# A change to a kernel

A Trainium2 kernel in raw Bass. Each change is traced through the code before it is run; then its result is given, and at the end why.

## The inputs

The reference program's inputs, by name, type and shape:

~~~text
L0_attn_x: float32 [2, 1024, 256]
L0_attn_Wqk: float32 [256, 256]
L0_attn_bqk: float32 [256]
L0_attn_Wv: float32 [256, 256]
L0_attn_bv: float32 [256]
L0_attn_Wu: float32 [256, 256]
L0_attn_bu: float32 [256]
L0_attn_Wo: float32 [256, 256]
L0_attn_bo: float32 [256]
L0_attn_ln_g: float32 [256]
L0_attn_ln_b: float32 [256]
L0_ffn_gate_w: float32 [8, 256]
L0_ffn_w1: float32 [8, 512, 256]
L0_ffn_w2: float32 [8, 256, 512]
L0_ffn_w3: float32 [8, 512, 256]
~~~

## The kernel

This version passes the check below. Parts that the changes do not touch are left out, as marked.

~~~python
import math
from contextlib import ExitStack
import concourse.bass as bass
from concourse import mybir
F32 = mybir.dt.float32
F16 = mybir.dt.float16
I32 = mybir.dt.int32
ALU = mybir.AluOpType
ACT = mybir.ActivationFunctionType
AX = mybir.AxisListType
P = 128
D = 256
KD = D // P
TOKENS = 2048
BATCHES = 2
TT = TOKENS // P
TB = TT // BATCHES
NP = TT // 2
HD = 16
E = 8
I = 512
IC = I // P
TOPK = 2
ST = TOPK * TOKENS // P + E - 1
PADS = ST - TOPK * TOKENS // P
WCOLS = 2 * KD * I + IC * D
W1, W3, W2 = 0, KD * I, 2 * KD * I
ROW = D + 2
AC = E + 4 * D
GATE, WU, WQ, WO = 0, E, E + D, E + 3 * D
SCALE = 64.0
K_SCALE = SCALE
V_SCALE = 2.0 * SCALE
KV_SCALE = 1.0 / K_SCALE
EPS = 1e-5
BIG = 1e30
CH = 4
NEWTON = 3
RSQRT_OPS = 2 + 3 * NEWTON
def build(nc, x, wattn, wexp, params, bias_rows, out):
    ctx = ExitStack()
    with ctx:
        def sb(name, shape, dt=F32):
            return ctx.enter_context(nc.sbuf_tensor(name, shape, dt))
        def psum(name):
            return ctx.enter_context(nc.psum_tensor(name, [P, 512], F32))
        def sem(name):
            return ctx.enter_context(nc.semaphore(name))
        def view(base, start, shape, dt=F32):
            n = 1
            for s in shape:
                n *= s
            words = n if dt != F16 else n // 2
            v = base[:, start:start + words]
            if dt != F32:
                v = v.bitcast(dt)
            if len(shape) == 2:
                v = v.rearrange("p (a b) -> p a b", b=shape[1])
            if len(shape) == 3:
                v = v.rearrange("p (a b c) -> p a b c", b=shape[1], c=shape[2])
            return v
        regions = sb("regions", [P, (E + 2) * WCOLS])
        w16 = regions[:, 0:E * WCOLS].bitcast(F16).rearrange("p (e h c) -> p e h c", e=E, h=2)
        attn32 = view(regions, 9 * WCOLS, [KD * AC])
        wa16 = sb("wa16", [P, 2, KD * AC], F16)
        area = sb("area", [P, TT * D])
# ... lines 67 to 81 left out
        before = sb("before", [P, E, E])
# ... lines 83 to 87 left out
        rstd = sb("rstd", [P, TT])
        m16 = sb("m16", [P, TT, E], F16)
        slot = sb("slot", [P, TOPK, TT], I32)
        gap_in = sb("gap_in", [P, TT])
        gate2 = sb("gate2", [P, TT])
        warm = sb("warm", [P, 1])
        padslot = sb("padslot", [P, PADS], I32)
        tile_expert = sb("tile_expert", [P, ST], I32)
        kv16 = sb("kv16", [P, BATCHES, 2, KD * P], F16)
        kvm = sb("kvm", [P, KD, P])
        log_scale = sb("log_scale", [P, 1])
        newton = sb("newton", [P, 2, TT])
        shift = sb("shift", [P, TT])
        kv32 = [view(area, 512 * r, [2 * D]) for r in range(CH)]
        krow = view(area, 2048, [CH, 2 * D], F16)
        vrow = view(area, 3072, [CH, 2 * D], F16)
        n32 = view(area, 512, [2, D])
        n16 = view(area, 1024, [2, 2 * D], F16)
        yT = view(area, 1536, [KD, 2 * P])
        z32 = view(area, 2048, [KD * 2 * P])
        z16 = view(area, 2560, [2, KD * 2 * P], F16)
        fin = view(area, 3072, [2, D])
        stats2 = view(area, 3584, [2, 6])
        mv2 = view(area, 3600, [2, 2])
        rstd2 = view(area, 3608, [2])
        stage = regions[:, E * WCOLS:(E + 2) * WCOLS]
        xg = [view(stage, 256 * r, [2 * KD, P], F16) for r in range(4)]
        meta = [view(stage, 1024 + 4 * r, [2]) for r in range(4)]
        s32 = [view(stage, 1040 + 512 * r, [I]) for r in range(2)]
        h32 = [view(stage, 2064 + 512 * r, [I]) for r in range(2)]
        h16 = [view(stage, 3088 + 512 * r, [2, I], F16) for r in range(2)]
        ysb = [view(stage, 4112 + 256 * r, [D]) for r in range(2)]
# ... lines 120 to 122 left out
        ps_qv, ps_kv = bank[2:4] + bank[6:8], bank[4:6]
# ... lines 124 to 127 left out
        slots = nc.dram_tensor("slots", [ST * P, ROW], F32, kind="Internal").ap()
# ... lines 129 to 144 left out
        w_scaled = sem("w_scaled")
        w_lo_pool = sem("w_lo_pool")
# ... lines 147 to 161 left out
        mask_ready = sem("mask_ready")
        ranks_done = sem("ranks_done")
        gate_ready = sem("gate_ready")
        slot_ready = sem("slot_ready")
        scattered1 = [sem(f"scattered1_{g}") for g in range(TT // CH)]
        pads_scattered = sem("pads_scattered")
        gate2_placed = sem("gate2_placed")
        scattered2 = sem("scattered2")
        base_written = sem("base_written")
        qv_done = sem("qv_done")
        exps_ready = sem("exps_ready")
        kv32_ready = sem("kv32_ready")
        kvh_ready = sem("kvh_ready")
        kvl_ready = sem("kvl_ready")
        kT_done = sem("kT_done")
        kv_mm = sem("kv_mm")
        kvm_ready = sem("kvm_ready")
        kv_hi = sem("kv_hi")
        kv_ready = sem("kv_ready")
        xg_loaded = [sem(f"xg_loaded{r}") for r in range(4)]
        meta_loaded = [sem(f"meta_loaded{r}") for r in range(4)]
        hT_done = [sem(f"hT_done{r}") for r in range(2)]
        a_done = sem("a_done")
        b_done = sem("b_done")
        s_ready = sem("s_ready")
        h_ready = sem("h_ready")
# ... lines 188 to 211 left out
        def wait(eng, semaphore, value):
            if not (isinstance(value, int) and value <= 0):
                eng.wait_ge(semaphore, value)
        def hold(eng, semaphore, value):
            eng.wait_ge(semaphore, value)
            eng.sem_inc(held, 1)
# ... lines 218 to 222 left out
        def loops(make):
            make(0, 0)
            return [(1, NP // BATCHES, 0), (NP // BATCHES, NP, 1)]
        block = ctx.enter_context(nc.Block())
        @block.sync
        def _(sp):
            sp.dma_start(view(area, 0, [CH, D]), x_tiles[:, 0:CH, :]).then_inc(x_first, 16)
            sp.dma_start(qv_bias[:], bias_rows[0:2 * D].unsqueeze(0)).then_inc(qv_bias_loaded, 16)
            sp.dma_start(view(area, CH * D, [TT - CH, D]), x_tiles[:, CH:TT, :]).then_inc(x_rest, 16)
            sp.dma_start(attn32, wattn).then_inc(attn_loaded, 16)
            sp.dma_start(par[:], params).then_inc(bias_loaded, 16)
            sp.dma_start(o_bias[:], bias_rows[2 * D:3 * D].partition_broadcast(P)).then_inc(bias_loaded, 16)
            def load_expert(e):
                sp.dma_start(regions[:, (e + 2) * WCOLS:(e + 3) * WCOLS], wexp[e]).then_inc(raw_loaded[e], 16)
            for e in range(E - 1):
                load_expert(e)
            sp.wait_ge(attn_lo, 1 + KD)
            load_expert(E - 1)
            for g in range(TT // CH):
                sp.wait_ge(kvl_ready, 2 * CH * (g + 1))
                sp.dma_start_transpose(kT[:, CH * g:CH * (g + 1), :, :].rearrange("p t c i -> p (t c) i"),
                                       krow[:, :, :].rearrange("p t d -> p (t d)")).then_inc(kT_done, 16)
                if g == 0:
                    sp.dma_start(out[0:TOKENS, :], x).then_inc(base_written, 16)
                    sp.wait_ge(consts_ready, 1)
                    sp.dma_start(out[TOKENS:TOKENS + P, :], padrow[:, 0:D]).then_inc(base_written, 16)
            for g in range(TT // CH):
                sp.wait_ge(scattered1[g], 16 * CH)
            sp.wait_ge(pads_scattered, 16 * PADS)
            sp.wait_ge(scattered2, 16 * TT)
            sp.wait_ge(w_lo, E - 2)
            def load_x(t, r, first=False):
                if not first:
                    hold(sp, b_done, t - 3)
                sp.dma_start_transpose(
                    xg[r], slots16[bass.ds(t, 1), :, 0:2 * D].rearrange("a p c -> (a p) c")
                ).then_inc(xg_loaded[r], 16)
            def slot_step(t, r, first=False, more=True):
                r2 = r % 2
                hold(sp, hl_ready, t + 1)
# ... lines 263 to 279 left out
            for t in range(4 * NP, ST):
                slot_step(t, t % 4, more=t + 3 < ST)
            sp.wait_ge(y_added, 16 * ST)
            sp.wait_ge(fin_added, 16 * NP)
        @block.gpsimd
        def _(pool):
# ... lines 286 to 292 left out
            g.iota(rev[:], pattern=[[-1, E]], base=E, channel_multiplier=0,
                   allow_small_or_imprecise_dtypes=True).then_inc(pool_const, 1)
            g.iota(step128[:], pattern=[[P, TT]], base=0, channel_multiplier=0,
                   allow_small_or_imprecise_dtypes=True).then_inc(pool_const, 1)
            g.iota(tile_no[:], pattern=[[1, ST]], base=0, channel_multiplier=0,
                   allow_small_or_imprecise_dtypes=True).then_inc(pool_const, 1)
            g.iota(pad_no[:], pattern=[[P, PADS]], base=0, channel_multiplier=1,
                   allow_small_or_imprecise_dtypes=True).then_inc(pool_const, 1)
            g.iota(xrow[:, :, D:D + 1].bitcast(I32), pattern=[[P, TT], [0, 1]], base=0,
                   channel_multiplier=1).then_inc(pool_const, 1)
            pool.wait_ge(pool_const, 11)
            g.affine_select(out=ident[:], in_=ident[:], compare_op=ALU.not_equal, fill=1.0, base=0,
                            pattern=[[-1, P]], channel_multiplier=1).then_inc(pool_const, 1)
# ... lines 306 to 312 left out
            g.iota(padrow[:, D:D + 1].bitcast(I32), pattern=[[0, 1]], base=TOKENS,
                   channel_multiplier=1).then_inc(pool_const, 1)
            pool.wait_ge(pool_const, 16)
            g.affine_select(out=blocks, in_=blocks, compare_op=ALU.is_ge, fill=0.0, base=HD - 1,
                            pattern=[[HD, P // HD], [0, HD]], channel_multiplier=-1).then_inc(consts_ready, 1)
            pool.wait_ge(qv_bias_loaded, 16)
            g.tensor_scalar(qv_bias[:, 0:D], qv_bias[:, 0:D], SCALE, SCALE, ALU.mult, ALU.add
                            ).then_inc(bias_scaled, 1)
            g.tensor_scalar(qv_bias[:, D:2 * D], qv_bias[:, D:2 * D], SCALE, None, ALU.mult
                            ).then_inc(bias_scaled, 1)
            pool.wait_ge(bias_hi, 1)
            g.tensor_tensor(qv_bias16[:, 1, :], qv_bias[:], qv_bias16[:, 0, :], ALU.subtract
                            ).then_inc(bias_lo, 1)
            for t in range(TT):
                pool.wait_ge(xh_ready, t + 1)
                g.tensor_tensor(xrow16[:, t, D:2 * D], xn32[:, t, :], xrow16[:, t, 0:D],
                                ALU.subtract).then_inc(xl_ready, 1)
            pool.wait_ge(w_scaled, 1)
            g.tensor_tensor(w16[:, 0, 1, :], regions[:, 2 * WCOLS:3 * WCOLS], w16[:, 0, 0, :],
                            ALU.subtract).then_inc(w_lo_pool, 1)
            def scatter(index, row):
                return g.indirect_dma_start(slots, bass.IndirectOffsetOnAxis(ap=index, axis=0), row, None)
            pool.wait_ge(slot_ready, 1)
            pool.wait_ge(xl_ready, TT)
            pool.wait_ge(gate_ready, 2)
            for t in range(TT):
                scatter(slot[:, 0, t:t + 1], xrow[:, t, :]).then_inc(scattered1[t // CH], 16)
            pool.wait_ge(slot_ready, 2)
            for c in range(PADS):
                scatter(padslot[:, c:c + 1], padrow[:]).then_inc(pads_scattered, 16)
            for c in range(TT // CH):
                pool.wait_ge(scattered1[c], 16 * CH)
                g.tensor_copy(xrow[:, CH * c:CH * (c + 1), D + 1:D + 2],
                              gate2[:, CH * c:CH * (c + 1)].unsqueeze(2)).then_inc(gate2_placed, 1)
                pool.wait_ge(gate2_placed, c + 1)
                for t in range(CH * c, CH * (c + 1)):
                    scatter(slot[:, 1, t:t + 1], xrow[:, t, :]).then_inc(scattered2, 16)
            def add_expert(t, r, r2):
                hold(pool, y_ready, t + 1)
                g.indirect_dma_start(out, bass.IndirectOffsetOnAxis(ap=meta[r][:, 0:1].bitcast(I32), axis=0),
                                     ysb[r2], None, compute_op=ALU.add).then_inc(y_added, 16)
                pool.wait_ge(y_added, 16 * (t + 1))
            def add_attention(p):
                hold(pool, fin_ready, p + 1)
                g.dma_start(out_pairs[:, bass.ds(p, 1), :, :].rearrange("p a j d -> p (a j) d"), fin,
                            accum_op=ALU.add).then_inc(fin_added, 16)
                pool.wait_ge(fin_added, 16 * (p + 1))
            def step(p, b):
                for r in range(4):
                    add_expert(4 * p + r, r, r % 2)
                add_attention(p)
            pool.wait_ge(base_written, 32)
            for lo, hi, b in loops(step):
                with pool.Fori(lo, hi) as p:
# ... lines 367 to 370 left out
        def _(act):
# ... lines 372 to 374 left out
            act.wait_ge(bias_scaled, 2)
            a.activation(qv_bias16[:, 0, :], qv_bias[:], ACT.Copy).then_inc(bias_hi, 1)
            def x_hi(t):
                act.wait_ge(xn_ready, t + 1)
                a.activation(xrow16[:, t, 0:D], xn32[:, t, :], ACT.Copy).then_inc(xh_ready, 1)
            def xT_out(t):
                act.wait_ge(x_turned, t + 1)
                a.activation(xT[:, t, :, :].rearrange("p c i -> p (c i)"), ps_x[t % CH][:],
                             ACT.Copy).then_inc(xT_act, 1)
            for t in range(CH):
                x_hi(t)
            for t in range(CH):
                xT_out(t)
            act.wait_ge(attn_loaded, 16)
            a.activation(wa16[:, 0, :], attn32, ACT.Copy, scale=SCALE).then_inc(attn_hi, 1)
            x_hi(CH)
            x_hi(CH + 1)
            x_hi(CH + 2)
            for t in range(CH, TT, 2):
                for more in (t + 3, t + 4):
                    if more < TT:
                        x_hi(more)
                xT_out(t)
            def raw(e):
                return regions[:, (e + 2) * WCOLS:(e + 3) * WCOLS]
            def hi(e):
                act.wait_ge(raw_loaded[e], 16)
                a.activation(w16[:, e, 0, :], raw(e), ACT.Copy, scale=SCALE).then_inc(w_hi, 1)
            hi(0)
            act.wait_ge(w_hi, 1)
            a.activation(raw(0), raw(0), ACT.Copy, scale=SCALE).then_inc(w_scaled, 1)
            act.wait_ge(gap_ready, 1)
            a.activation(gate2[:], gap_in[:], ACT.Exp, scale=1.0 / SCALE).then_inc(gexp_ready, 1)
            hi(1)
            def exps(i, first=False):
                for r in range(CH):
                    t = CH * i + r
                    act.wait_ge(qv_done, t + 1)
                    if not first:
                        act.wait_ge(kvl_ready, 2 * (t + 1 - CH))
                    a.activation(kv32[r][:, 0:D], ps_qv[r][:, 0:D], ACT.Exp, bias=log_scale[:, 0:1],
                                 scale=1.0 / SCALE).then_inc(exps_ready, 1)
                    a.activation(kv32[r][:, D:2 * D], ps_qv[r][:, D:2 * D], ACT.Tanh, scale=0.5 / SCALE
                                 ).then_inc(exps_ready, 1)
            def halves(i, first=False):
                if not first:
                    act.wait_ge(kT_done, 16 * i)
                for r in range(CH):
                    t = CH * i + r
                    act.wait_ge(kv32_ready, 2 * (t + 1))
                    if not first:
                        act.wait_ge(kv_mm, t + 1 - CH)
                    a.activation(krow[:, r, 0:D], kv32[r][:, 0:D], ACT.Copy, bias=-SCALE
                                 ).then_inc(kvh_ready, 1)
                    a.activation(vrow[:, r, 0:D], kv32[r][:, D:2 * D], ACT.Copy
                                 ).then_inc(kvh_ready, 1)
            def kv_halves(b):
                act.wait_ge(kvm_ready, 2 * (b + 1))
                a.activation(kv16[:, b, 0, :], kvm[:, :, :].rearrange("p c d -> p (c d)"), ACT.Copy
                             ).then_inc(kv_hi, 1)
            def u_out(p):
                act.wait_ge(u_done, p + 1)
                if p == 0:
                    act.wait_ge(bias_loaded, 32)
                for c in range(KD):
                    a.activation(uT[:, (p * KD + c) * 2 * P:(p * KD + c + 1) * 2 * P],
                                 ps_u[p % 2][:, c * 2 * P:(c + 1) * 2 * P], ACT.Identity,
                                 bias=par[:, 0, c:c + 1], scale=1.0 / SCALE).then_inc(uT_ready, 1)
            exps(0, first=True)
            act.wait_ge(w_lo_pool, 1)
            hi(2)
            halves(0, first=True)
            act.wait_ge(w_lo, 1)
            hi(3)
            exps(1)
            act.wait_ge(w_lo, 2)
            hi(4)
            u_out(0)
            u_out(1)
            halves(1)
            act.wait_ge(w_lo, 3)
            hi(5)
            exps(2)
            act.wait_ge(w_lo, 4)
            hi(6)
            u_out(2)
            u_out(3)
            halves(2)
            kv_halves(0)
            exps(3)
            act.wait_ge(w_lo, 5)
            hi(7)
            halves(3)
            for p in range(NP // 2, NP):
                u_out(p)
            a.activation(warm[:], log_scale[:], ACT.Silu).then_inc(warm_done, 1)
            kv_halves(1)
            def silu(t, r2):
                act.wait_ge(a_done, t + 1)
                wait(act, h_ready, t - 1)
                a.activation(s32[r2], ps_a[r2][:], ACT.Silu, scale=1.0 / SCALE).then_inc(s_ready, 1)
            def h_hi(t, r2, visit2):
                act.wait_ge(h_ready, t + 1)
                wait(act, hT_done[r2], 16 * visit2)
                a.activation(h16[r2][:, 0, :], h32[r2], ACT.Copy).then_inc(hh_ready, 1)
            def y_out(t, r, r2, visit):
                act.wait_ge(y_done, t + 1)
                act.wait_ge(meta_loaded[r], 16 * (visit + 1))
                wait(act, y_added, 16 * (t - 1))
                a.activation(ysb[r2], ps_y[r2][:, 0:D], ACT.Copy, scale=meta[r][:, 1:2]
                             ).then_inc(y_ready, 1)
            def u_gates(p):
                pair = uT[:, bass.ds(p * KD * 2 * P, KD * 2 * P)]
                if isinstance(p, int) and p == 0:
                    act.wait_ge(uT_ready, KD * NP)
                a.activation(pair, pair, ACT.Silu).then_inc(gates_ready, 1)
            def n_hi(p):
                act.wait_ge(n_ready, 2 * (p + 1))
                wait(act, nT_done, p)
                a.activation(n16[:, :, 0:D], n32, ACT.Copy).then_inc(nh_ready, 1)
            def y_norm(p):
                act.wait_ge(nT_done, p + 1)
                wait(act, z_ready, p)
                for c in range(KD):
                    a.activation(yT[:, c, :], ps_c0[:, c * 2 * P:(c + 1) * 2 * P], ACT.Identity,
                                 bias=par[:, 2, c:c + 1], scale=par[:, 1, c:c + 1]).then_inc(yT_ready, 1)
            def z_hi(p):
                act.wait_ge(z_ready, p + 1)
                wait(act, f_done, p)
                a.activation(z16[:, 0, :], z32, ACT.Copy).then_inc(zh_ready, 1)
            def step(p, b):
                t = 4 * p
# ... lines 507 to 536 left out
        def _(dve):
            v = nc.vector
            v.memset(log_scale[:], math.log(SCALE) - 1.0).then_inc(log_scale_set, 1)
            def rsqrt(y, var, ve, sq, eps, done, call):
                n = [RSQRT_OPS * call]
                def link(instruction):
                    n[0] = n[0] + 1
                    instruction.then_inc(done, 1)
                    dve.wait_ge(done, n[0])
# ... lines 546 to 552 left out
            def norm(t0, n, call):
                for t in range(t0, t0 + n):
                    v.bn_stats(stats[:, t, :], area[:, t * D:(t + 1) * D]).then_inc(st_done, 1)
                for t in range(t0, t0 + n):
                    dve.wait_ge(st_done, t + 1)
                    v.bn_aggr(mv[:, t, :], stats[:, t, :]).then_inc(mv_done, 1)
                dve.wait_ge(mv_done, t0 + n)
                rsqrt(rstd[:, t0:t0 + n], mv[:, t0:t0 + n, 1:2].rearrange("p t a -> p (t a)"),
                      newton[:, 0, t0:t0 + n], newton[:, 1, t0:t0 + n], EPS, rstd_done, call)
                v.scalar_tensor_tensor(shift[:, t0:t0 + n], mv[:, t0:t0 + n, 0:1].rearrange("p t a -> p (t a)"),
                                       -1.0, rstd[:, t0:t0 + n], ALU.mult, ALU.mult).then_inc(shift_ready, 1)
            def rows(t0, n):
                for t in range(t0, t0 + n):
                    v.tensor_scalar(xn32[:, t, :], area[:, t * D:(t + 1) * D], rstd[:, t:t + 1], shift[:, t:t + 1],
                                    ALU.mult, ALU.add).then_inc(xn_ready, 1)
            def attn_part(chunks, c0, c1):
                def cols(u):
                    return u.rearrange("p (k c) -> p k c", c=AC)[:, chunks, c0:c1]
                v.scalar_tensor_tensor(cols(wa16[:, 1, :]), cols(attn32), SCALE, cols(wa16[:, 0, :]),
                                       ALU.mult, ALU.subtract).then_inc(attn_lo, 1)
            dve.wait_ge(x_first, 16)
            norm(0, CH, 0)
# ... lines 575 to 589 left out
            def expert_lo(e):
                dve.wait_ge(w_hi, e + 1)
                v.scalar_tensor_tensor(w16[:, e, 1, :], regions[:, (e + 2) * WCOLS:(e + 3) * WCOLS], SCALE,
                                       w16[:, e, 0, :], ALU.mult, ALU.subtract).then_inc(w_lo, 1)
            at = [TT * D // 2]
            def tmp(shape):
                n = 1
                for s in shape:
                    n *= s
                at[0] += n
                return view(area, at[0] - n, shape)
            count = [0]
            def chain(instruction):
                count[0] += 1
                instruction.then_inc(route_step, 1)
                dve.wait_ge(route_step, count[0])
# ... lines 606 to 617 left out
            def per_tile(u):
                return u.unsqueeze(2).broadcast_to([P, TT, E])
            def per_expert(u):
                return u.unsqueeze(1).broadcast_to([P, TT, E])
# ... lines 622 to 630 left out
            chain(v.tensor_reduce(second, sc2, AX.X, ALU.max))
            v.tensor_tensor(gap_in[:], second, first, ALU.subtract).then_inc(gap_ready, 1)
            chain(v.tensor_tensor(hit2, sc2, per_tile(second), ALU.is_equal))
            chain(v.tensor_tensor(pick, hit2, per_expert(rev[:]), ALU.mult))
            chain(v.tensor_reduce(i2, pick, AX.X, ALU.max))
            chain(v.tensor_tensor(hit2, per_expert(rev[:]), per_tile(i2), ALU.is_equal))
            v.tensor_tensor(m16[:], hit1, hit2, ALU.add).then_inc(mask_ready, 1)
            dve.wait_ge(ranks_done, 1)
            total = ps_route[:, TT * E:TT * E + E]
# ... lines 640 to 663 left out
            chain(v.tensor_reduce(padn, padf, AX.X, ALU.add))
            v.tensor_tensor(padslot[:], padn, pad_no[:], ALU.add).then_inc(slot_ready, 1)
            chain(v.tensor_tensor(end, base, tiles, ALU.add))
            chain(v.tensor_tensor(expf, end[:, 0:E - 1].unsqueeze(1).broadcast_to([P, ST, E - 1]),
                                  tile_no[:].unsqueeze(2).broadcast_to([P, ST, E - 1]), ALU.is_le))
            chain(v.tensor_reduce(expn, expf, AX.X, ALU.add))
            v.tensor_copy(tile_expert[:], expn).then_inc(slot_ready, 1)
            def kv_maps(i):
                for r in range(CH):
                    t = CH * i + r
                    dve.wait_ge(exps_ready, 2 * (t + 1))
                    v.scalar_tensor_tensor(kv32[r][:, 0:D], kv32[r][:, 0:D], SCALE, ps_qv[r][:, 0:D],
                                           ALU.min, ALU.max).then_inc(kv32_ready, 1)
                    v.scalar_tensor_tensor(kv32[r][:, D:2 * D], kv32[r][:, D:2 * D], 1.0,
                                           ps_qv[r][:, D:2 * D], ALU.add, ALU.mult).then_inc(kv32_ready, 1)
            def kv_rows_lo(i):
                for r in range(CH):
                    t = CH * i + r
                    dve.wait_ge(kvh_ready, 2 * (t + 1))
                    v.scalar_tensor_tensor(krow[:, r, D:2 * D], kv32[r][:, 0:D], -SCALE,
                                           krow[:, r, 0:D], ALU.add, ALU.subtract).then_inc(kvl_ready, 1)
                    v.tensor_tensor(vrow[:, r, D:2 * D], kv32[r][:, D:2 * D],
                                    vrow[:, r, 0:D], ALU.subtract).then_inc(kvl_ready, 1)
            def kv_blocks(b):
                dve.wait_ge(kv_mm, TB * (b + 1))
                if b > 0:
                    dve.wait_ge(kv_ready, b)
                for c in range(KD):
                    v.tensor_tensor(kvm[:, c, :], ps_kv[c][:, 0:P], kv_mask[:], ALU.mult
                                    ).then_inc(kvm_ready, 1)
            def kv_lo(b):
                dve.wait_ge(kv_hi, b + 1)
                v.tensor_tensor(kv16[:, b, 1, :], kvm[:, :, :].rearrange("p c d -> p (c d)"),
                                kv16[:, b, 0, :], ALU.subtract).then_inc(kv_ready, 1)
            kv_maps(0)
            expert_lo(1)
            kv_rows_lo(0)
            expert_lo(2)
            kv_maps(1)
            expert_lo(3)
            kv_rows_lo(1)
            expert_lo(4)
            kv_maps(2)
            kv_blocks(0)
            expert_lo(5)
            kv_rows_lo(2)
            kv_lo(0)
            expert_lo(6)
            kv_maps(3)
            kv_rows_lo(3)
            expert_lo(7)
            kv_blocks(1)
            kv_lo(1)
            def h_mul(t, r2):
                dve.wait_ge(b_done, t + 1)
                dve.wait_ge(s_ready, t + 1)
                wait(dve, hh_ready, t - 1)
                v.scalar_tensor_tensor(h32[r2], ps_b[r2][:], 1.0 / SCALE, s32[r2],
                                       ALU.mult, ALU.mult).then_inc(h_ready, 1)
            def h_lo(t, r2):
                dve.wait_ge(hh_ready, t + 1)
                v.tensor_tensor(h16[r2][:, 1, :], h32[r2], h16[r2][:, 0, :], ALU.subtract
                                ).then_inc(hl_ready, 1)
            def center(p):
# ... lines 728 to 736 left out
                for j in range(2):
                    v.tensor_scalar(n32[:, j, :], ps_c1[:, j * D:(j + 1) * D], mv2[:, j, 0:1],
                                    rstd2[:, j:j + 1], ALU.subtract, ALU.mult).then_inc(n_ready, 1)
            def n_lo(p):
                dve.wait_ge(nh_ready, p + 1)
                v.tensor_tensor(n16[:, :, D:2 * D], n32, n16[:, :, 0:D], ALU.subtract
                                ).then_inc(nl_ready, 1)
            def z_mul(p):
                dve.wait_ge(yT_ready, 2 * (p + 1))
                dve.wait_ge(gates_ready, p + 1)
                v.tensor_tensor(z32, yT[:, :, :].rearrange("p c t -> p (c t)"),
                                uT[:, bass.ds(p * KD * 2 * P, KD * 2 * P)], ALU.mult).then_inc(z_ready, 1)
            def z_lo(p):
                dve.wait_ge(zh_ready, p + 1)
                v.tensor_tensor(z16[:, 1, :], z32, z16[:, 0, :], ALU.subtract).then_inc(zl_ready, 1)
            def finish(p):
                dve.wait_ge(f_done, p + 1)
                wait(dve, fin_added, 16 * p)
                v.scalar_tensor_tensor(fin, ps_c1[:, :].rearrange("p (j d) -> p j d", d=D), 1.0 / SCALE,
                                       o_bias[:].unsqueeze(1).broadcast_to([P, 2, D]),
                                       ALU.mult, ALU.add).then_inc(fin_ready, 1)
            def step(p, b):
                t = 4 * p
# ... lines 760 to 781 left out
        def _(pe):
            mm = nc.tensor.matmul
            PASSES = ((0, 0), (0, 1), (1, 0))
            def turn_x(t):
                pe.wait_ge(xl_ready, t + 1)
                if t >= CH:
                    wait_xT(t - CH)
                for c in range(2 * KD):
                    last = mm(ps_x[t % CH][:, c * P:(c + 1) * P], xrow16[:, t, c * P:(c + 1) * P], ident[:],
                              start=True, stop=True)
                last.then_inc(x_turned, 1)
            def wait_xT(t):
                if t > CH and t % 2 == 1:
                    pe.wait_ge(xT_dve, (t - CH + 1) // 2)
                else:
                    pe.wait_ge(xT_act, t + 1 if t < CH else CH + (t - CH) // 2 + 1)
            def score(t):
                wait_xT(t)
                for k in range(KD):
                    for n, (w, d) in enumerate(PASSES):
                        last = mm(ps_gate[:, t * E:(t + 1) * E], xT[:, t, KD * d + k, :],
                                  wa16[:, w, k * AC + GATE:k * AC + GATE + E],
                                  start=(k == 0 and n == 0), stop=(k == KD - 1 and n == 2))
                last.then_inc(scores_done, 1)
            pe.wait_ge(consts_ready, 1)
            for t in range(TT):
                turn_x(t)
                if t == CH + 2:
                    pe.wait_ge(attn_lo, 1)
                if t >= CH + 2:
                    score(t - CH - 2)
            for t in range(TT - CH - 2, TT):
                score(t)
            def qv(t):
                r = t % CH
                wait(pe, kv32_ready, 2 * (t + 1 - CH))
                for n in range(2):
                    mm(ps_qv[r][:], ones[0:1, :], qv_bias16[:, n, :], start=(n == 0), stop=False)
                for k in range(KD):
                    for n, (w, d) in enumerate(PASSES):
                        last = mm(ps_qv[r][:], xT[:, t, KD * d + k, :],
                                  wa16[:, w, k * AC + WQ:k * AC + WQ + 2 * D],
                                  start=False, stop=(k == KD - 1 and n == 2))
                last.then_inc(qv_done, 1)
            pe.wait_ge(attn_lo, 1 + KD)
            pe.wait_ge(bias_lo, 1)
            qv(0)
            pe.wait_ge(mask_ready, 1)
            mm(ps_route[:, 0:TT * E], strict[:], m16[:, :, :].rearrange("p t e -> p (t e)"),
               start=True, stop=False)
            for s in range(1, TT):
                mm(ps_route[:, s * E:TT * E], ones[:], m16[:, 0:TT - s, :].rearrange("p t e -> p (t e)"),
                   start=False, stop=(s == TT - 1))
            for s in range(TT):
                last = mm(ps_route[:, TT * E:TT * E + E], ones[:], m16[:, s, :],
                          start=(s == 0), stop=(s == TT - 1))
            last.then_inc(ranks_done, 1)
            def kv(t):
                r = t % CH
                start, stop = t % TB == 0, t % TB == TB - 1
                pe.wait_ge(kvl_ready, 2 * (t + 1))
                if t == TB:
                    pe.wait_ge(kvm_ready, KD)
                for c in range(KD):
                    for n, (w, d) in enumerate(PASSES):
                        last = mm(ps_kv[c][:, 0:P], krow[:, r, w * D + c * P:w * D + (c + 1) * P],
                                  vrow[:, r, d * D + c * P:d * D + (c + 1) * P],
                                  start=(start and n == 0), stop=(stop and n == 2), skip_group_check=True)
                last.then_inc(kv_mm, 1)
            for t in range(1, CH):
                qv(t)
            def u_proj(p):
                if p == 0:
                    pe.wait_ge(slot_ready, 3)
                if p >= 2:
                    pe.wait_ge(uT_ready, 2 * (p - 1))
                for c in range(KD):
                    for k in range(KD):
                        at = k * AC + WU + c * P
                        for n, (w, d) in enumerate(PASSES):
                            last = mm(ps_u[p % 2][:, c * 2 * P:(c + 1) * 2 * P].rearrange("p (j i) -> p j i", j=2),
                                      wa16[:, w, at:at + P], xT[:, 2 * p:2 * p + 2, KD * d + k, :],
                                      start=(k == 0 and n == 0), stop=(k == KD - 1 and n == 2))
                last.then_inc(u_done, 1)
            for g in range(TT // CH):
                if g + 1 < TT // CH:
                    for t in range(CH * (g + 1), CH * (g + 2)):
                        qv(t)
                for t in range(CH * g, CH * (g + 1)):
                    kv(t)
                u_proj(2 * g)
                u_proj(2 * g + 1)
            def expert_of(t):
                return pe.value_load(tile_expert[0:1, bass.ds(t, 1)], min_val=0, max_val=E - 1)
            def hidden(t, r, r2, visit):
                e = expert_of(t)
                pe.wait_ge(xg_loaded[r], 16 * (visit + 1))
                for bank_, col, done, taken in ((ps_a[r2], W1, a_done, s_ready), (ps_b[r2], W3, b_done, h_ready)):
                    wait(pe, taken, t - 1)
                    for k in range(KD):
                        at = col + k * I
                        for n, (w, d) in enumerate(PASSES):
                            last = mm(bank_[:], xg[r][:, KD * d + k, :],
                                      w16[:, bass.ds(e, 1), w, at:at + I].rearrange("p a c -> p (a c)"),
                                      start=(k == 0 and n == 0), stop=(k == KD - 1 and n == 2))
                    last.then_inc(done, 1)
            def down(t, r2, visit2):
                e = expert_of(t)
                pe.wait_ge(hT_done[r2], 16 * (visit2 + 1))
                wait(pe, y_ready, t - 1)
                for c in range(IC):
                    at = W2 + c * D
                    for n, (w, d) in enumerate(PASSES):
                        last = mm(ps_y[r2][:, 0:D], hT[r2][:, IC * d + c, :],
                                  w16[:, bass.ds(e, 1), w, at:at + D].rearrange("p a c -> p (a c)"),
                                  start=(c == 0 and n == 0), stop=(c == IC - 1 and n == 2))
                last.then_inc(y_done, 1)
            def q_kv(p, b):
                wait(pe, fin_ready, p)
                for j in range(2):
                    for c in range(KD):
                        for n, (w, d) in enumerate(PASSES):
                            last = mm(ps_c1[:, j * D + c * P:j * D + (c + 1) * P],
                                      kT[:, bass.ds(2 * p + j, 1), KD * d + c, :].rearrange("p a i -> p (a i)"),
                                      kv16[:, b, w, c * P:(c + 1) * P],
                                      start=(n == 0), stop=(n == 2))
                last.then_inc(o_done, 1)
            def turn(p):
                pe.wait_ge(nl_ready, p + 1)
                wait(pe, yT_ready, 2 * p)
                for c in range(KD):
                    for j in range(2):
                        for w in range(2):
                            last = mm(ps_c0[:, c * 2 * P + j * P:c * 2 * P + (j + 1) * P],
                                      n16[:, j, w * D + c * P:w * D + (c + 1) * P], ident[:],
                                      start=(w == 0), stop=(w == 1))
                last.then_inc(nT_done, 1)
            def project(p):
                pe.wait_ge(zl_ready, p + 1)
                for j in range(2):
                    for c in range(KD):
                        at = c * AC + WO
                        for n, (w, d) in enumerate(PASSES):
                            last = mm(ps_c1[:, j * D:(j + 1) * D],
                                      z16[:, d, c * 2 * P + j * P:c * 2 * P + (j + 1) * P],
                                      wa16[:, w, at:at + D],
                                      start=(c == 0 and n == 0), stop=(c == KD - 1 and n == 2))
                last.then_inc(f_done, 1)
            def step(p, b):
                t = 4 * p
# ... lines 932 to 935 left out
                else:
                    pe.wait_ge(kT_done, 16 * (TT // CH))
                    pe.wait_ge(kv_ready, BATCHES)
                q_kv(p, b)
                hidden(t + 1, 1, 1, p)
                if rest:
                    down(t - 1, 1, 2 * p - 1)
                hidden(t + 2, 2, 0, p)
                down(t, 0, 2 * p)
                if rest:
                    turn(p)
                hidden(t + 3, 3, 1, p)
                if not rest:
                    turn(p)
                down(t + 1, 1, 2 * p)
                project(p)
            pe.wait_ge(slot_ready, 3)
            pe.wait_ge(w_lo_pool, 1)
            pe.wait_ge(w_lo, E - 1)
            pe.wait_ge(uT_ready, 2 * NP)
            for lo, hi, b in loops(step):
                with pe.Fori(lo, hi) as p:
                    step(p, b)
            for t in range(4 * NP, ST):
                hidden(t, t % 4, t % 2, t // 4)
                down(t - 2, t % 2, (t - 2) // 2)
            for t in range(ST - 2, ST):
                down(t, t % 2, t // 2)
def kernel(**inputs):
    import numpy as np
    import concourse.bacc as bacc
    from concourse.bass_utils import run_bass_kernel_spmd
    def get(name):
        return np.ascontiguousarray(inputs["L0_" + name])
# ... lines 970 to 973 left out
    def chunks(w):
        e, k, m = w.shape
        return w.reshape(e, k // P, P, m).transpose(0, 2, 1, 3).reshape(e, P, k // P * m)
# ... lines 977 to 984 left out
    args = [nc.dram_tensor(n, a.shape, mybir.dt.from_np(a.dtype), kind="ExternalInput").ap()
            for n, a in arrays.items()]
    out = nc.dram_tensor("out", (TOKENS + P, D), F32, kind="ExternalOutput").ap()
# ... lines 988 to 991 left out
~~~

## The check

Each version is built for the chip and then run in the instruction-level simulator with its race detector on. The run must end, and the outputs must be finite and agree with the reference within bounds. A version can fail by a data race, a semaphore race, a deadlock, NaN or inf, wrong values, a read of memory that it has not written, or a refusal by the build. The simulator fills memory that was never written with NaN and refuses most reads of bytes that still belong to an earlier tile. The race detector takes semaphore waits and drains, with what follows from them, as order. Queue order serves between TensorE's matmuls and transposes, except in the row-tile case below; on another engine it does not order a compute instruction's write after an earlier compute instruction's read, whatever the distance. It also counts as data races, when nothing orders them, two engines on one PSUM bank and 32-partition quadrant, reads included; two matmuls from different row tiles of one tiling mode into one bank and quadrant; and two Pool instructions in which different Q7 cores both read or both write the same 16 partitions, the cores being counted from each operand's start partition. A wait on an engine's compute instruction covers its earlier compute instructions. Most reads of SBUF or PSUM bytes last written under another tensor's name are refused, padding included.

## Change 1, to the kernel above

~~~diff
--- before.py
+++ after.py
@@ -100,7 +100,6 @@
         shift = sb("shift", [P, TT])
         kv32 = [view(area, 512 * r, [2 * D]) for r in range(CH)]
         krow = view(area, 2048, [CH, 2 * D], F16)
-        vrow = view(area, 3072, [CH, 2 * D], F16)
         n32 = view(area, 512, [2, D])
         n16 = view(area, 1024, [2, 2 * D], F16)
         yT = view(area, 1536, [KD, 2 * P])
@@ -171,8 +170,8 @@
         qv_done = sem("qv_done")
         exps_ready = sem("exps_ready")
         kv32_ready = sem("kv32_ready")
-        kvh_ready = sem("kvh_ready")
-        kvl_ready = sem("kvl_ready")
+        kh_ready = sem("kh_ready")
+        kl_ready = sem("kl_ready")
         kT_done = sem("kT_done")
         kv_mm = sem("kv_mm")
         kvm_ready = sem("kvm_ready")
@@ -239,7 +238,7 @@
             sp.wait_ge(attn_lo, 1 + KD)
             load_expert(E - 1)
             for g in range(TT // CH):
-                sp.wait_ge(kvl_ready, 2 * CH * (g + 1))
+                sp.wait_ge(kl_ready, CH * (g + 1))
                 sp.dma_start_transpose(kT[:, CH * g:CH * (g + 1), :, :].rearrange("p t c i -> p (t c) i"),
                                        krow[:, :, :].rearrange("p t d -> p (t d)")).then_inc(kT_done, 16)
                 if g == 0:
@@ -327,9 +326,11 @@
                 pool.wait_ge(xh_ready, t + 1)
                 g.tensor_tensor(xrow16[:, t, D:2 * D], xn32[:, t, :], xrow16[:, t, 0:D],
                                 ALU.subtract).then_inc(xl_ready, 1)
-            pool.wait_ge(w_scaled, 1)
-            g.tensor_tensor(w16[:, 0, 1, :], regions[:, 2 * WCOLS:3 * WCOLS], w16[:, 0, 0, :],
-                            ALU.subtract).then_inc(w_lo_pool, 1)
+            for n in range(2):
+                part = slice(n * WCOLS // 2, (n + 1) * WCOLS // 2)
+                pool.wait_ge(w_scaled, n + 1)
+                g.tensor_tensor(w16[:, 0, 1, part], regions[:, 2 * WCOLS:3 * WCOLS][:, part],
+                                w16[:, 0, 0, part], ALU.subtract).then_inc(w_lo_pool, 1)
             def scatter(index, row):
                 return g.indirect_dma_start(slots, bass.IndirectOffsetOnAxis(ap=index, axis=0), row, None)
             pool.wait_ge(slot_ready, 1)
@@ -402,7 +403,9 @@
                 a.activation(w16[:, e, 0, :], raw(e), ACT.Copy, scale=SCALE).then_inc(w_hi, 1)
             hi(0)
             act.wait_ge(w_hi, 1)
-            a.activation(raw(0), raw(0), ACT.Copy, scale=SCALE).then_inc(w_scaled, 1)
+            for n in range(2):
+                part = raw(0)[:, n * WCOLS // 2:(n + 1) * WCOLS // 2]
+                a.activation(part, part, ACT.Copy, scale=SCALE).then_inc(w_scaled, 1)
             act.wait_ge(gap_ready, 1)
             a.activation(gate2[:], gap_in[:], ACT.Exp, scale=1.0 / SCALE).then_inc(gexp_ready, 1)
             hi(1)
@@ -411,7 +414,8 @@
                     t = CH * i + r
                     act.wait_ge(qv_done, t + 1)
                     if not first:
-                        act.wait_ge(kvl_ready, 2 * (t + 1 - CH))
+                        act.wait_ge(kl_ready, t + 1 - CH)
+                        act.wait_ge(kv_mm, t + 1 - CH)
                     a.activation(kv32[r][:, 0:D], ps_qv[r][:, 0:D], ACT.Exp, bias=log_scale[:, 0:1],
                                  scale=1.0 / SCALE).then_inc(exps_ready, 1)
                     a.activation(kv32[r][:, D:2 * D], ps_qv[r][:, D:2 * D], ACT.Tanh, scale=0.5 / SCALE
@@ -422,12 +426,11 @@
                 for r in range(CH):
                     t = CH * i + r
                     act.wait_ge(kv32_ready, 2 * (t + 1))
-                    if not first:
-                        act.wait_ge(kv_mm, t + 1 - CH)
                     a.activation(krow[:, r, 0:D], kv32[r][:, 0:D], ACT.Copy, bias=-SCALE
-                                 ).then_inc(kvh_ready, 1)
-                    a.activation(vrow[:, r, 0:D], kv32[r][:, D:2 * D], ACT.Copy
-                                 ).then_inc(kvh_ready, 1)
+                                 ).then_inc(kh_ready, 1)
+                    act.wait_ge(kh_ready, 2 * t + 1)
+                    a.activation(kv32[r][:, 0:D], kv32[r][:, 0:D], ACT.Copy, bias=-SCALE
+                                 ).then_inc(kh_ready, 1)
             def kv_halves(b):
                 act.wait_ge(kvm_ready, 2 * (b + 1))
                 a.activation(kv16[:, b, 0, :], kvm[:, :, :].rearrange("p c d -> p (c d)"), ACT.Copy
@@ -441,7 +444,7 @@
                                  ps_u[p % 2][:, c * 2 * P:(c + 1) * 2 * P], ACT.Identity,
                                  bias=par[:, 0, c:c + 1], scale=1.0 / SCALE).then_inc(uT_ready, 1)
             exps(0, first=True)
-            act.wait_ge(w_lo_pool, 1)
+            act.wait_ge(w_lo_pool, 2)
             hi(2)
             halves(0, first=True)
             act.wait_ge(w_lo, 1)
@@ -462,11 +465,13 @@
             halves(2)
             kv_halves(0)
             exps(3)
+            u_out(4)
+            u_out(5)
+            halves(3)
             act.wait_ge(w_lo, 5)
             hi(7)
-            halves(3)
-            for p in range(NP // 2, NP):
-                u_out(p)
+            u_out(6)
+            u_out(7)
             a.activation(warm[:], log_scale[:], ACT.Silu).then_inc(warm_done, 1)
             kv_halves(1)
             def silu(t, r2):
@@ -676,14 +681,12 @@
                                            ALU.min, ALU.max).then_inc(kv32_ready, 1)
                     v.scalar_tensor_tensor(kv32[r][:, D:2 * D], kv32[r][:, D:2 * D], 1.0,
                                            ps_qv[r][:, D:2 * D], ALU.add, ALU.mult).then_inc(kv32_ready, 1)
-            def kv_rows_lo(i):
+            def k_lo(i):
                 for r in range(CH):
                     t = CH * i + r
-                    dve.wait_ge(kvh_ready, 2 * (t + 1))
-                    v.scalar_tensor_tensor(krow[:, r, D:2 * D], kv32[r][:, 0:D], -SCALE,
-                                           krow[:, r, 0:D], ALU.add, ALU.subtract).then_inc(kvl_ready, 1)
-                    v.tensor_tensor(vrow[:, r, D:2 * D], kv32[r][:, D:2 * D],
-                                    vrow[:, r, 0:D], ALU.subtract).then_inc(kvl_ready, 1)
+                    dve.wait_ge(kh_ready, 2 * (t + 1))
+                    v.tensor_tensor(krow[:, r, D:2 * D], kv32[r][:, 0:D], krow[:, r, 0:D],
+                                    ALU.subtract).then_inc(kl_ready, 1)
             def kv_blocks(b):
                 dve.wait_ge(kv_mm, TB * (b + 1))
                 if b > 0:
@@ -697,20 +700,20 @@
                                 kv16[:, b, 0, :], ALU.subtract).then_inc(kv_ready, 1)
             kv_maps(0)
             expert_lo(1)
-            kv_rows_lo(0)
+            k_lo(0)
             expert_lo(2)
             kv_maps(1)
             expert_lo(3)
-            kv_rows_lo(1)
+            k_lo(1)
             expert_lo(4)
             kv_maps(2)
             kv_blocks(0)
             expert_lo(5)
-            kv_rows_lo(2)
+            k_lo(2)
             kv_lo(0)
             expert_lo(6)
             kv_maps(3)
-            kv_rows_lo(3)
+            k_lo(3)
             expert_lo(7)
             kv_blocks(1)
             kv_lo(1)
@@ -839,17 +842,15 @@
             def kv(t):
                 r = t % CH
                 start, stop = t % TB == 0, t % TB == TB - 1
-                pe.wait_ge(kvl_ready, 2 * (t + 1))
+                pe.wait_ge(kh_ready, 2 * (t + 1))
+                pe.wait_ge(kv32_ready, 2 * (t + 1))
                 if t == TB:
                     pe.wait_ge(kvm_ready, KD)
                 for c in range(KD):
-                    for n, (w, d) in enumerate(PASSES):
-                        last = mm(ps_kv[c][:, 0:P], krow[:, r, w * D + c * P:w * D + (c + 1) * P],
-                                  vrow[:, r, d * D + c * P:d * D + (c + 1) * P],
-                                  start=(start and n == 0), stop=(stop and n == 2), skip_group_check=True)
+                    last = mm(ps_kv[c][:, 0:P], kv32[r][:, c * P:(c + 1) * P],
+                              kv32[r][:, D + c * P:D + (c + 1) * P], start=start, stop=stop,
+                              skip_group_check=True)
                 last.then_inc(kv_mm, 1)
-            for t in range(1, CH):
-                qv(t)
             def u_proj(p):
                 if p == 0:
                     pe.wait_ge(slot_ready, 3)
@@ -867,10 +868,14 @@
                 if g + 1 < TT // CH:
                     for t in range(CH * (g + 1), CH * (g + 2)):
                         qv(t)
+                if 2 * g + 2 == NP:
+                    u_proj(2 * g)
+                    u_proj(2 * g + 1)
                 for t in range(CH * g, CH * (g + 1)):
                     kv(t)
-                u_proj(2 * g)
-                u_proj(2 * g + 1)
+                if 2 * g + 2 < NP:
+                    u_proj(2 * g)
+                    u_proj(2 * g + 1)
             def expert_of(t):
                 return pe.value_load(tile_expert[0:1, bass.ds(t, 1)], min_val=0, max_val=E - 1)
             def hidden(t, r, r2, visit):
@@ -950,7 +955,7 @@
                 down(t + 1, 1, 2 * p)
                 project(p)
             pe.wait_ge(slot_ready, 3)
-            pe.wait_ge(w_lo_pool, 1)
+            pe.wait_ge(w_lo_pool, 2)
             pe.wait_ge(w_lo, E - 1)
             pe.wait_ge(uT_ready, 2 * NP)
             for lo, hi, b in loops(step):
~~~

### Trace

1. Hunks in the diff's order.
   - The `vrow` view (area 3072 to 4095) goes; `krow` stays at area 2048.
   - Semaphores `kvh_ready`, `kvl_ready` become `kh_ready`, `kl_ready`.
   - SP: the transpose waits `kl_ready` at `CH*(g+1)`.
   - Pool: the expert 0 low part is in two halves of `WCOLS`; `w_lo_pool` reaches 2.
   - ACT: `raw(0)` is scaled in two halves; `w_scaled` reaches 2.
   - ACT `exps`: waits `kl_ready` and `kv_mm`. `halves`: writes `krow`, then shifts the K half of `kv32` in place; two `kh_ready` per t.
   - ACT: `w_lo_pool` wait becomes 2; `u_out(4..7)`, `halves(3)`, `hi(7)` are reordered.
   - DVE: `k_lo` replaces `kv_rows_lo`.
   - PE `kv`: one fp32 matmul per c from `kv32`, new waits; the loop `for t in range(1, CH): qv(t)` is deleted; `u_proj(6)`, `u_proj(7)` go ahead of `kv(12..15)`; the final wait is `w_lo_pool` 2.

2. Expert 0. `WCOLS` is 2·2·512 + 4·256 = 3072, so the halves are 0:1536 and 1536:3072. ACT waits `w_hi` 1 before scaling in place, and Pool waits `w_scaled` n+1 before reading half n. Does `hi(2)`, which writes over raw 0's region, come after both Pool halves? `act.wait_ge(w_lo_pool, 2)` stands before it. Each Pool half covers all 128 partitions with operands starting at partition 0, so each core keeps its own sixteen. PE also asks for 2. This closes.

3. `krow`. `halves(i)` for i>0 waits `kT_done` 16·i, so the transpose of group i-1 has finished. PE no longer reads `krow`, so losing the `kv_mm` wait there costs nothing. `k_lo` reads `krow` hi and shifted `kv32` after `kh_ready` 2(t+1), for t=0 value 2. The in-place shift waits `kh_ready` 2t+1, so it follows the first ACTIVATE's read. SP waits `kl_ready` 4, 8, 12, 16, matching one increment per tile; the wait also covers the hi halves, since `k_lo` waited for them.

4. `kv32`. `kv(t)` waits `kh_ready` 2(t+1) for the shifted K and `kv32_ready` 2(t+1) for V. The next writer of slot r is `exps` at t+4, which waits `kl_ready` t+1 (DVE's read) and `kv_mm` t+1 (PE's read). Operands are fp32 in SBUF, 128 by 128, output fp32 in one bank's columns 0:128: legal. `start` falls at t=0 and 8, `stop` at 7 and 15; each c has its own bank. Bank reuse at t=8 is held by `kvm_ready` 2. Nothing is open here.

5. Reordered ACT and PE work. `expert_lo(7)` needs `hi(7)`, and it comes after `k_lo(3)`, which needs `halves(3)`; ACT now has `halves(3)` then `hi(7)`, and `hi(7)` needs `w_lo` 5, met by earlier DVE work. `u_proj(6)` needs `uT_ready` 10 and `u_proj(7)` needs 12, which `u_out(4)` and `u_out(5)` give. `u_out(4)` and `u_out(5)` need `u_done` 5 and 6, issued at g=2 after `kv(8..11)`. No cycle comes from this ordering alone.

6. The deleted loop. Which calls of `qv` remain? `qv(0)` stands before the route matmuls. The group loop runs `for t in range(CH * (g + 1), CH * (g + 2))` when g+1 < 4: g=0 gives 4..7, g=1 gives 8..11, g=2 gives 12..15. No other hunk adds a `qv` call, and the printed text around the routing block holds none. Tiles 1, 2 and 3 are therefore never projected. `last.then_inc(qv_done, 1)` runs 1 + 12 = 13 times in all.

7. First trips with 13 increments. `exps` at t=0 waits `qv_done` 1: met. `kv_maps(0)` at t=0 raises `kv32_ready` to 2. PE's next is `qv(4)`, waiting `2*(4+1-4)` = 2, so it writes `ps_qv[0]` and `qv_done` becomes 2. `exps` at t=1 waits 2, met by that wrong tile, and reads `ps_qv[1]`, which no `qv` has written. It holds whatever earlier phase used bank 3; the assignment of `ps_x` is left out, so NaN or finite stale data cannot be decided here. `qv(5)` then waits `kv32_ready` 4, after both readers of bank 3. Tiles 2 and 3 go the same way, with `qv(6)` and `qv(7)`. Thus each write follows the reads of its bank: no race arises, only wrong contents.

8. A middle trip. After `qv(7)`, `qv_done` is 5. `exps` at t=4 waits 5: met. At t=5 it waits 6, which is `qv(8)`, and that waits `kv32_ready` 10, given by tile 4. At t=8 it waits 9, which is `qv(11)`, waiting `kv32_ready` 16, given by tile 7. The chain advances one tile at a time, and the `kv_mm` waits do not close a cycle: tile 5's `exps` needs `kv_mm` 2, from `kv(1)` at g=0, ahead of `qv(8)`. From tile 4 on, the bank read holds the right tile.

9. The last trips. `exps` at t=12 waits `qv_done` 13, which is `qv(15)`; that waits `kv32_ready` 2·12 = 24, met by tile 11. Then `exps(3)` at t=13 waits `act.wait_ge(qv_done, t + 1)` = 14. No fourteenth increment exists, so ACT stops for ever. DVE then waits in `kv_maps(3)` for `exps_ready` 28, PE runs out at `u_proj(7)`, needing `uT_ready` 12, or later, and SP waits `kl_ready` 16. The Trainium skill names an unsatisfiable set of semaphore waits as a cause of a kernel-level hang.

10. Weighing. The halved weight work, the fp32 `kv` matmul and the new `kv32` hold all close. The missing `qv(1..3)` do two things: tiles 1 to 3 take foreign PSUM contents, possibly unwritten ones depending on an unseen bank list, and the count of `qv_done` ends one short of the first unmet wait. The hang is certain on every schedule, and no output comparison is reached. A refused read of an unwritten bank is the lesser possibility. The forecast is a deadlock with ACT held at `qv_done` 14.

Verdict before the run: it deadlocks (chance of passing: 3 in 100).

### Result

The version deadlocked.

~~~text
DeadlockException: Deadlock detected!
simulate(): machine quiescent with 51 timeline(s) still parked — deadlock:
  core 0 I-1565: parked on SemWait { wait: SyncWait { sync_type: semaphore, id: 153, ant_name: Some("exps_ready"), wait_mode: sem_ge_imm, wait_value: Some(28), wait_reg: None }, receive_overhead_ns: 7 }
  core 0 I-2446: parked on SemWait { wait: SyncWait { sync_type: semaphore, id: 182, ant_name: Some("uT_ready"), wait_mode: sem_ge_imm, wait_value: Some(10), wait_reg: None }, receive_overhead_ns: 29 }
[cut]
~~~

## Trying a fix

Steps 6 and 9 found it: `qv(1)` to `qv(3)` went with the deleted loop, so `qv_done` ends at 13. The printed waits fit: DVE's `exps_ready` 28 is tile 13, and PE's `uT_ready` 10 is `u_proj(6)`, with `u_out(4)` behind the stopped `exps(3)`. The message is cut; a repair must supply the three projections.

~~~diff
--- before.py
+++ after.py
@@ -852,4 +852,6 @@
                               skip_group_check=True)
                 last.then_inc(kv_mm, 1)
+            for t in range(1, CH):
+                qv(t)
             def u_proj(p):
                 if p == 0:
~~~

With `qv(1)` to `qv(3)` back before the group loop, `qv_done` reaches 16 and tiles 1 to 3 get their own projections. `exps(3)` then ends, `u_out(4)` and `u_out(5)` release `u_proj(6)` and `u_proj(7)`, and `halves(3)` releases `kv(12)` onward. The remaining risk is a race or value fault in the fp32 `kv` path or in left-out lines that the deadlock hid; the printed waits show none. Chance of passing: 88 in 100.

The patched version passed the check.

The pass confirms that `qv_done` now reaches 16 and that tiles 1 to 3 are projected before use; the reordered `u_proj`, the fp32 `kv` and the halved expert 0 work pass with it. The version was not run on a chip. The patch cures the fault, adds no wait, and gives up only the deletion of the loop. The printed lines show no other place to mend.

## Why change 1 failed

The rule that decides the case comes from the code: `act.wait_ge(qv_done, t + 1)` asks for a count, and a wait above the total of all increments never ends. Before the change the loop over `range(1, CH)` supplied the three increments between `qv(0)` and the group loop, so total and largest wait were both 16. A chip would hang too; the Trainium skill's page on debugging hangs lists unsatisfiable semaphore waits as a cause.

The trace in hindsight. The forecast was right. Step 6 decided it by counting the remaining `qv` calls, and step 9 carried that count to the wait that nothing meets.

Step 9 is false in "PE runs out at `u_proj(7)`, needing `uT_ready` 12": PE parks one call earlier, in `u_proj(6)`, because `u_out(4)` stands after `exps(3)` on ACT.

Step 7's doubt, stale PSUM for tiles 1 to 3, rested partly on the left-out `ps_x` banks. The printed message reports no refused read, and the values those tiles took are not shown. The patched version lacks this second fault, since `qv(1)` to `qv(3)` run there.

To carry over. When a change moves or deletes calls that increment a semaphore, recount every call that remains and compare the semaphore's total increments with the largest value any engine waits for.
